# A change to a kernel

A Trainium2 kernel in Tile for eight cores. Each change is traced through the code before it is run; then its result is given, and at the end why.

## The inputs

From the reference program:

~~~python
kernel_name = 'mk_xattn_ffn_d1_seqx_r4_475a6a'
~~~

The reference program's inputs, by name, type and shape, before any split over the cores:

~~~text
x: bfloat16 [2, 512, 512]
ctx_2048: bfloat16 [2, 1024, 512]
L0_xattn_q_w: bfloat16 [512, 512]
L0_xattn_q_b: bfloat16 [512]
L0_xattn_k_w: bfloat16 [512, 512]
L0_xattn_k_b: bfloat16 [512]
L0_xattn_v_w: bfloat16 [512, 512]
L0_xattn_v_b: bfloat16 [512]
L0_xattn_k_img_w: bfloat16 [512, 512]
L0_xattn_k_img_b: bfloat16 [512]
L0_xattn_v_img_w: bfloat16 [512, 512]
L0_xattn_v_img_b: bfloat16 [512]
L0_xattn_o_w: bfloat16 [512, 512]
L0_xattn_o_b: bfloat16 [512]
L0_xattn_norm_q_w: bfloat16 [512]
L0_xattn_norm_k_w: bfloat16 [512]
L0_xattn_norm_k_img_w: bfloat16 [512]
L0_ffn_in_gamma: bfloat16 [512]
L0_ffn_in_beta: bfloat16 [512]
L0_ffn_agg_w: bfloat16 [512, 512]
L0_ffn_agg_b: bfloat16 [512]
L0_ffn_pn_gamma: bfloat16 [512]
L0_ffn_pn_beta: bfloat16 [512]
L0_ffn_d1_w: bfloat16 [512, 2048]
L0_ffn_d1_b: bfloat16 [2048]
L0_ffn_d2_w: bfloat16 [2048, 512]
L0_ffn_d2_b: bfloat16 [512]
L0_ffn_bc_w: bfloat16 [512, 512]
L0_ffn_bc_b: bfloat16 [512]
L0_ffn_gate_w: bfloat16 [512, 512]
L0_ffn_gate_b: bfloat16 [512]
L0_ffn_out_gamma: bfloat16 [512]
L0_ffn_out_beta: bfloat16 [512]
~~~

## The kernel

This version passes the check below.

~~~python
import math
import concourse.bass as bass
from concourse import mybir
from concourse.masks import make_identity
BF = mybir.dt.bfloat16
F32 = mybir.dt.float32
AF = mybir.ActivationFunctionType
ALU = mybir.AluOpType
AX = mybir.AxisListType
A8 = ("core_a", "core_b", "hbm")
A4 = ("core_b", "hbm")
def input_shard_spec():
    s = {"ctx_2048": ("core_a", None, None)}
    for n in ("q", "k", "v", "k_img", "v_img"):
        s[f"L0_xattn_{n}_w"] = (A4, None)
        s[f"L0_xattn_{n}_b"] = (A4,)
    for n in ("q", "k", "k_img"):
        s[f"L0_xattn_norm_{n}_w"] = (A4,)
    s["L0_ffn_d1_w"] = (None, A8)
    s["L0_ffn_d1_b"] = (A8,)
    s["L0_ffn_d2_w"] = (A8, None)
    return s
ERF_P = [-2.72614225801306e-10, 2.77068142495902e-08, -2.10102402082508e-06, -5.69250639462346e-05,
         -7.34990630326855e-04, -2.95459980854025e-03, -1.60960333262415e-02]
ERF_Q = [0.0, 0.0, -1.45660718464996e-05, -2.13374055278905e-04, -1.68282697438203e-03, -7.37332916720468e-03,
         -1.42647390514189e-02]
ORDER = "bbbcbcbbbcbbcbbbbbbcccbbccbbbbbccbbbbbbbcbbcbccbbbcbbbccbcbccbcbbcbcbcccbbbcbccbbcbcbbccbbcbcbbc"
def kernel(tc, ins, outs):
    nc = tc.nc
    V, S, G, T = nc.vector, nc.scalar, nc.gpsimd, nc.tensor
    out = outs[0]
    X = lambda n: ins["L0_xattn_" + n]
    Fn = lambda n: ins["L0_ffn_" + n]
    with tc.sbuf_pool(name="sb", bufs=1) as sb, tc.psum_pool(name="psc", bufs=2) as psc, \
            tc.psum_pool(name="poz", bufs=1) as poz, tc.psum_pool(name="pm", bufs=2) as pm, tc.manual_schedule():
        _n = [0]
        def tl(shape, dt=F32, name=None):
            _n[0] += 1
            return sb.tile(shape, dt, name=(name or "t") + str(_n[0]))
        r_ss = tl([128, 8, 10], F32, "r_ss")
        r_sq = tl([128, 8, 4], F32, "r_sq")
        r_al = tl([128, 8, 1], BF, "r_al")
        rst9 = [tl([128, 9, 8], F32, "rst9") for _ in range(4)]
        r_at = tl([128, 8, 64], BF, "r_at")
        r_fin = tl([128, 8, 512], BF, "r_fin")
        shared = [r_ss, r_sq, r_al, r_at, r_fin]
        pm_i = [0]
        def bank(dt=F32):
            return pm.tile([128, 512 if dt == F32 else 1024], dt, name="m")
        with tc.collective(replica_groups=[list(range(8))], shared_outs=[t[:] for t in shared] + [t[:, 0:8, :] for t in rst9], sems=9) as cc:
            sems = list(cc.sems)
            ctx = tl([128, 8, 512], BF, "ctx")
            csrc = ins["ctx_2048"][0].rearrange("(t p) c -> p t c", p=128)
            wn = {}
            for n in ("k_img", "k", "q", "v_img", "v"):
                wn[n] = tl([128, 512], BF, "w" + n)
            vec = tl([45, 128], BF, "vec")
            row = lambda ap: ap.rearrange("(r f) -> r f", f=128)
            chunked = lambda ap: ap.rearrange("(t p) c -> p t c", p=128)
            one = lambda ap: ap.rearrange("(o f) -> o f", o=1)
            D = nc.sync.dma_start
            ident = tl([128, 128], BF, "ident")
            make_identity(nc, ident[:])
            vecB = tl([2, 128], BF, "vecB")
            vecX = tl([8, 128], BF, "vecX")
            vecQ = tl([4, 128], BF, "vecQ")
            vecV = tl([2, 128], BF, "vecV")
            xs = tl([128, 4, 512], BF, "xs")
            rows = tl([128, 4, 512], BF, "rows")
            for i in range(4):
                V.memset(rows[:, i], 0.0)
            S.dma_start(out=wn["k_img"][:], in_=X("k_img_w")[:, :])
            D(out=ctx[:, 0:2], in_=csrc[:, 0:2])
            S.dma_start(out=wn["k"][:], in_=X("k_w")[:, :])
            D(out=ctx[:, 2:4], in_=csrc[:, 2:4])
            S.dma_start(out=ctx[:, 4:6], in_=csrc[:, 4:6])
            D(out=ctx[:, 6:8], in_=csrc[:, 6:8])
            S.preload_act_table_set("natural_log_exp_and_others")
            for r, ap in enumerate((X("k_b"), X("k_img_b"))):
                G.dma_start(out=vecB[r:r + 1, :], in_=row(ap[:]))
            G.dma_start(out=vecX[:], in_=ins["x"][:, 511, :].rearrange("b (c f) -> b c f", f=128))
            for r, ap in enumerate((X("q_b"), X("norm_q_w"), X("norm_k_w"), X("norm_k_img_w"))):
                G.dma_start(out=vecQ[r:r + 1, :], in_=row(ap[:]))
            for r, ap in enumerate((X("v_b"), X("v_img_b"))):
                G.dma_start(out=vecV[r:r + 1, :], in_=row(ap[:]))
            D(out=wn["q"][:], in_=X("q_w")[:, :])
            bS = nc.sync.partition_id()
            xsrc = ins["x"][bass.ds(bS // 4, 1)].rearrange("o (t p) c -> p (o t) c", p=128)
            D(out=xs[:, 0:2], in_=xsrc[:, 0:2])
            D(out=wn["v_img"][:], in_=X("v_img_w")[:, :])
            D(out=wn["v"][:], in_=X("v_w")[:, :])
            D(out=xs[:, 2:4], in_=xsrc[:, 2:4])
            own = tl([128, 4, 512], BF, "own")
            for i in range(4):
                D(out=own[:, i], in_=X("o_w")[128 * i:128 * i + 128, :])
            for r, ap in ((0, Fn("d1_b")), (2, Fn("in_gamma")), (6, Fn("in_beta")), (10, Fn("agg_b")), (14, Fn("pn_gamma")),
                          (18, Fn("pn_beta")), (22, Fn("d2_b")), (26, X("o_b"))):
                k = ap.shape[0] // 128
                D(out=vec[r:r + k, :], in_=row(ap[:]))
            D(out=rows[0:1, 3, 0:128], in_=one(X("q_b")[:]))
            aggw = tl([128, 4, 512], BF, "aggw")
            for i in range(4):
                D(out=aggw[:, i], in_=Fn("agg_w")[128 * i:128 * i + 128, :])
            d1 = tl([128, 4, 256], BF, "d1")
            for i in range(2):
                D(out=d1[:, 2 * i:2 * i + 2], in_=chunked(Fn("d1_w")[:, :])[:, 2 * i:2 * i + 2])
            d2 = tl([128, 2, 512], BF, "d2")
            for i in range(2):
                D(out=d2[:, 1 * i:1 * i + 1], in_=chunked(Fn("d2_w")[:, :])[:, 1 * i:1 * i + 1])
            for i, ap in enumerate((X("o_b"), Fn("bc_b"), Fn("gate_b"))):
                D(out=rows[0:1, i], in_=one(ap[:]))
            bcw = tl([128, 4, 512], BF, "bcw")
            for i in range(4):
                D(out=bcw[:, i], in_=Fn("bc_w")[128 * i:128 * i + 128, :])
            gw = tl([128, 4, 512], BF, "gw")
            for i in range(4):
                D(out=gw[:, i], in_=Fn("gate_w")[128 * i:128 * i + 128, :])
            xres = tl([128, 512], BF, "xres")
            for b in range(2):
                D(out=xres[64 * b:64 * b + 64, :], in_=ins["x"][b, bass.ds(bS * 64, 64), :])
            og = tl([128, 512], BF, "og")
            D(out=og[:], in_=one(Fn("out_gamma")[:]).broadcast_to([128, 512]))
            ob = tl([128, 512], BF, "ob")
            D(out=ob[:], in_=one(Fn("out_beta")[:]).broadcast_to([128, 512]))
            ones = tl([128, 512], BF, "ones")
            V.memset(ones[:], 1.0)
            bV = V.partition_id()
            mat512 = tl([128, 128], F32, "mat512")
            V.memset(mat512[:], 1.0 / 512.0)
            sq2 = tl([128, 128], F32, "sq2")
            V.memset(sq2[:], math.sqrt(2.0) / 512.0)
            onesm = tl([128, 128], BF, "onesm")
            V.memset(onesm[:], 1.0)
            V.memset(onesm[0:1, :], 0.0)
            ind = tl([128, 4], F32, "ind")
            V.memset(ind[:], 0.0)
            for h in range(4):
                V.memset(ind[32 * h:32 * h + 32, h:h + 1], 1.0)
            eps = tl([128, 2], F32, "eps")
            V.memset(eps[:, 0:1], 1e-6)
            V.memset(eps[:, 1:2], 1e-5)
            mhalf = tl([128, 2], F32, "mhalf")
            V.memset(mhalf[:], -0.5)
            onef = tl([1, 128], F32, "onef")
            V.memset(onef[:], 1.0)
            ep4 = tl([1, 16], F32, "ep4")
            V.memset(ep4[:], 0.0)
            V.memset(ep4[0:1, 2:4], 2e-6)
            msk = tl([128, 9, 4], BF, "msk")
            V.memset(msk[:], 0.0)
            V.memset(msk[:, 2, :], -1e30)
            V.memset(msk[0:1, 2, :], 0.0)
            V.memset(msk[0:1, 3, :], -1e30)
            dm = tl([128, 8], BF, "dm")
            V.memset(dm[:], 0.0)
            vimp = tl([128, 128], BF, "vimp")
            V.memset(vimp[:], 0.0)
            rz = tl([128, 9], F32, "rz")
            V.memset(rz[:], 1.0)
            sD0 = tl([128, 4, 2, 7], F32, "sD0")
            sC = tl([128, 4, 2, 7], F32, "sC")
            wps = bank()
            for _ in range(6):
                T.matmul(wps[:], ones[:, 0:128], ones[:], start=True, stop=True)
            tb = [0]
            def tbank():
                tb[0] += 1
                k = tb[0] % 4
                if k == 1:
                    return poz.tile([128, 1024], BF, name="O")
                if k == 3:
                    return poz.tile([128, 1024], BF, name="Z")
                return bank(BF)
            cpy = {"v": V.tensor_copy, "s": S.copy}
            wT = {}
            def wtrans(n, e):
                ps = tbank()
                for c in range(4):
                    T.transpose(ps[:, 128 * c:128 * c + 128], wn[n][:, 128 * c:128 * c + 128], ident[:])
                wT[n] = tl([128, 4, 128], BF, "wT" + n)
                cpy[e](wT[n][:].rearrange("p a b -> p (a b)"), ps[:, 0:512])
            ctxT = tl([128, 4, 1024], BF, "ctxT")
            def ctrans(p):
                for half in range(2):
                    ps = tbank()
                    for ci in range(2):
                        for t in range(2):
                            c = 2 * half + ci
                            T.transpose(ps[:, 256 * ci + 128 * t:256 * ci + 128 * t + 128], ctx[:, 2 * p + t, 128 * c:128 * c + 128], ident[:])
                    cpy["vs"[half]](ctxT[:, 2 * half:2 * half + 2, 256 * p:256 * p + 256], ps[:, 0:512].rearrange("p (a b) -> p a b", a=2))
            kT = tl([128, 1024], BF, "kT")
            kq = tl([128, 1024], BF, "kq")
            xn = tl([128, 4, 512], BF, "xn")
            bst = tl([128, 4, 6], F32, "bst")
            mv = tl([128, 4, 2], F32, "mv")
            lnt = tl([128, 4], F32, "lnt")
            rx = tl([128, 4], F32, "rx")
            xT = tl([128, 4, 512], BF, "xT")
            def xstats(t0):
                for t in (t0, t0 + 1):
                    V.bn_stats(bst[:, t], xs[:, t])
                for t in (t0, t0 + 1):
                    V.bn_aggr(mv[:, t], bst[:, t])
            def xnorm(t0):
                S.activation(lnt[:, t0:t0 + 2], mv[:, t0:t0 + 2, 1], AF.Ln, bias=eps[:, 1:2])
                S.activation(rx[:, t0:t0 + 2], lnt[:, t0:t0 + 2], AF.Exp, scale=-0.5)
                for t, e in ((t0, V), (t0 + 1, V)):
                    e.tensor_scalar(xn[:, t], xs[:, t], mv[:, t, 0:1], rx[:, t:t + 1], op0=ALU.subtract, op1=ALU.mult)
            def kevac(pp, lo, hi, o, bi):
                n = hi - lo
                V.tensor_scalar(kT[:, lo:hi], pp[:, o:o + n], colB[:, bi:bi + 1], None, op0=ALU.add)
            vv = tl([128, 8, 128], BF, "vv")
            psV = []
            def vproj(hf):
                psV.append(psc.tile([128, 512], F32, name="sc"))
                for t in range(4 * hf, 4 * hf + 4):
                    w = "v_img" if t < 2 else "v"
                    for c in range(4):
                        T.matmul(psV[hf][:, 128 * (t % 4):128 * (t % 4) + 128], ctxT[:, c, 128 * t:128 * t + 128], wT[w][:, c], start=c == 0, stop=c == 3)
            def xbn(t):
                V.bn_stats(bst[:, t], xs[:, t])
            def xag(t0):
                for t in (t0, t0 + 1):
                    V.bn_aggr(mv[:, t], bst[:, t])
                S.activation(lnt[:, t0:t0 + 2], mv[:, t0:t0 + 2, 1], AF.Ln, bias=eps[:, 1:2])
                S.activation(rx[:, t0:t0 + 2], lnt[:, t0:t0 + 2], AF.Exp, scale=-0.5)
            def xap(t):
                V.tensor_scalar(xn[:, t], xs[:, t], mv[:, t, 0:1], rx[:, t:t + 1], op0=ALU.subtract, op1=ALU.mult)
            def warm(ps, k):
                for _ in range(k):
                    T.matmul(ps[:, 0:256], ones[:, 0:128], ones[:, 0:256], start=True, stop=True)
            ix = lambda t: t if t <= 2 else t + 1
            wtrans("k_img", "s")
            ctrans(0)
            wtrans("k", "s")
            ctrans(1)
            wp = psc.tile([128, 1024], F32, name="sc")
            warm(wp, 3)
            ctrans(2)
            def tcol(v, n):
                ps = tbank()
                T.transpose(ps[:, 0:n], v[:], ident[0:n, 0:n])
                col = tl([128, n], F32, "col")
                V.tensor_copy(col[:], ps[:, 0:n])
                return col
            colB = tcol(vecB, 2)
            ctrans(3)
            psA = psc.tile([128, 1024], F32, name="sc")
            for c in range(4):
                T.matmul(psA[:, 0:257], wT["k_img"][:, c], ctxT[:, c, 0:257], start=c == 0, stop=c == 3)
            kevac(psA, 0, 257, 0, 1)
            xbn(0)
            for c in range(4):
                T.matmul(psA[:, 512:767], wT["k"][:, c], ctxT[:, c, 257:512], start=c == 0, stop=c == 3)
            kevac(psA, 257, 512, 512, 0)
            colX = tcol(vecX, 8)
            xl = tl([128, 2, 4], F32, "xl")
            V.tensor_copy(xl[:, 0], colX[:, bass.ds((bV // 4) * 4, 4)])
            V.tensor_tensor(xl[:, 1], xl[:, 0], xl[:, 0], op=ALU.mult)
            xbn(1)
            psB = psc.tile([128, 512], F32, name="sc")
            for c in range(4):
                T.matmul(psB[:], wT["k"][:, c], ctxT[:, c, 512:1024], start=c == 0, stop=c == 3)
            psx = bank()
            T.matmul(psx[:, 0:8], mat512[:], xl[:].rearrange("p a b -> p (a b)"), start=True, stop=True)
            wtrans("q", "s")
            S.activation(kq[:, 0:512], kT[:, 0:512], AF.Square)
            lm = tl([128, 2], F32, "lm")
            V.reduce_sum(lm[:], psx[:, 0:8].rearrange("p (k c) -> p k c", c=4), axis=AX.X)
            lv = tl([128, 1], F32, "lv")
            V.scalar_tensor_tensor(out=lv[:], in0=lm[:, 0:1], scalar=lm[:, 0:1], in1=lm[:, 1:2], op0=ALU.mult, op1=ALU.subtract, reverse1=True)
            S.activation(lv[:], lv[:], AF.Ln, bias=eps[:, 1:2])
            lr = tl([128, 1], F32, "lr")
            S.activation(lr[:], lv[:], AF.Exp, scale=-0.5)
            xag(0)
            V.tensor_scalar(kT[:, 512:1024], psB[:], colB[:, 0:1], None, op0=ALU.add)
            V.tensor_tensor(kq[:, 512:1024], kT[:, 512:1024], kT[:, 512:1024], op=ALU.mult)
            xlb = tl([128, 4], BF, "xlb")
            V.tensor_scalar(xlb[:], xl[:, 0], lm[:, 0:1], lr[:], op0=ALU.subtract, op1=ALU.mult)
            wtrans("v_img", "s")
            wtrans("v", "s")
            colQ = tcol(vecQ, 4)
            pql = bank()
            for c in range(4):
                T.matmul(pql[:, 0:1], wT["q"][:, c], xlb[:, c:c + 1], start=c == 0, stop=c == 3)
            ql = tl([128, 1], F32, "ql")
            V.tensor_tensor(ql[:], pql[:, 0:1], colQ[:, 0:1], op=ALU.add)
            qlq = tl([128, 1], BF, "qlq")
            V.tensor_tensor(qlq[:], ql[:], ql[:], op=ALU.mult)
            pss = bank()
            for t in range(4):
                T.matmul(pss[:, ix(t):ix(t) + 1], kq[:, 128 * t:128 * t + 128], ones[:, 0:1], start=True, stop=True)
            T.matmul(pss[:, 3:4], kq[:, 256:384], ones[:, 0:1], start=True, stop=True)
            for t in range(4, 8):
                T.matmul(pss[:, ix(t):ix(t) + 1], kq[:, 128 * t:128 * t + 128], ones[:, 0:1], start=True, stop=True)
            T.matmul(pss[:, 9:10], ones[:, 0:128], qlq[:], start=True, stop=True)
            ssl = tl([128, 10], F32, "ssl")
            V.tensor_copy(ssl[:], pss[:, 0:10])
            n1 = cc.remote_dma_broadcast_einops(r_ss[:], ssl[:], remote_sem=sems[0], repeat="R p f -> S p R f")
            wqk = tl([128, 2], F32, "wqk")
            for i in range(2):
                V.scalar_tensor_tensor(out=wqk[:, i:i + 1], in0=colQ[:, 1:2], scalar=1.0 / math.sqrt(32.0), in1=colQ[:, 2 + i:3 + i],
                                       op0=ALU.mult, op1=ALU.mult)
            indw = tl([128, 2, 4], F32, "indw")
            for i in range(2):
                V.tensor_scalar(indw[:, i], ind[:], wqk[:, i:i + 1], None, op0=ALU.mult)
            qbd = tl([128, 4], BF, "qbd")
            qbi = tl([128, 4], BF, "qbi")
            V.tensor_scalar(qbd[:], indw[:, 0], ql[:], None, op0=ALU.mult)
            V.tensor_scalar(qbi[:], indw[:, 1], ql[:], None, op0=ALU.mult)
            rs = tl([128, 10], F32, "rs")
            qT = tl([128, 512], BF, "qT")
            qm = tl([128, 4, 512], BF, "qm")
            qmi = tl([128, 4, 512], BF, "qmi")
            oT = tl([128, 4, 512], BF, "oT")
            vb = tl([128, 1], F32, "vb")
            vbb = tl([128, 1], BF, "vbb")
            cols = tl([128, 45], F32, "cols")
            tb2 = [0]
            def obank():
                tb2[0] += 1
                return poz.tile([128, 1024], BF, name="OZ"[tb2[0] % 2])
            def obank32():
                tb2[0] += 1
                return poz.tile([128, 512], F32, name="OZ"[tb2[0] % 2])
            SAFE = 37.0
            aw = tl([128, 8], BF, "aw")
            qsq = tl([128, 512], BF, "qsq")
            thr = tl([8, 1], F32, "thr")
            rsg = tl([128, 9], F32, "rsg")
            flag = tl([1, 1], mybir.dt.int32, "flag")
            fv = {}
            def key_bound0():
                iw = indw[:].rearrange("p a h -> p (a h)")
                V.scalar_tensor_tensor(out=aw[:], in0=iw, scalar=-1.0, in1=iw, op0=ALU.mult, op1=ALU.max)
                ps = obank32()
                for i, t in enumerate((0, 1, 2, 2, 3, 4, 5, 6, 7)):
                    T.matmul(ps[:, 8 * i:8 * i + 8], kq[:, 128 * t:128 * t + 128], aw[:], start=True, stop=True)
                rst = tl([128, 9], F32, "rst")
                V.tensor_tensor(rst[:], rs[:, 0:9], rs[:, 0:9], op=ALU.mult)
                kr = tl([128, 9, 8], F32, "kr")
                V.tensor_tensor(kr[:], ps[:, 0:72].rearrange("p (t c) -> p t c", c=8), rst[:].unsqueeze(2).broadcast_to([128, 9, 8]), op=ALU.mult)
                fv["km"] = km = tl([128, 8], BF, "km")
                V.reduce_max(km[:], kr[:].rearrange("p t c -> p c t"), axis=AX.X)
            def key_bound1():
                ps = obank()
                T.transpose(ps[0:8, 0:128], fv["km"][:], ident[:])
                V.reduce_max(thr[:], ps[0:8, 0:128], axis=AX.X)
                V.tensor_scalar(thr[:], thr[:], 1.0 / SAFE ** 2, 1e-30, op0=ALU.mult, op1=ALU.add)
                V.reciprocal(thr[:], thr[:])
            def query_bound0():
                S.activation(qsq[:], qT[:], AF.Square)
                ps = obank32()
                T.matmul(ps[0:8, :], aw[:], qsq[:], start=True, stop=True)
                qx = tl([8, 1], F32, "qx")
                V.reduce_max(qx[:], ps[0:8, :], axis=AX.X)
                fv["ok"] = ok = tl([8, 128], BF, "ok")
                V.tensor_scalar(ok[:], ones[0:8, 0:128], qx[:], thr[:], op0=ALU.mult, op1=ALU.is_lt)
            def query_bound1():
                ps = obank32()
                T.matmul(ps[:, 0:1], fv["ok"][:], ones[0:8, 0:1], start=True, stop=True)
                V.scalar_tensor_tensor(out=rsg[:], in0=ps[:, 0:1].broadcast_to([128, 9]), scalar=7.5, in1=rs[:, 0:9], op0=ALU.is_ge, op1=ALU.mult)
                V.tensor_scalar(flag[:], ps[0:1, 0:1], 7.5, None, op0=ALU.is_lt)
            def load_flag():
                fv["flag"] = nc.values_load(flag[:], engines=[mybir.EngineType.PE, mybir.EngineType.Activation, mybir.EngineType.DVE],
                                            min_val=0, max_val=1)
            def consts():
                V.memset(sD0[:], 0.0)
                for i, v in enumerate(ERF_P):
                    V.memset(sC[:, :, 0, i:i + 1], v)
                for i, v in enumerate(ERF_Q):
                    V.memset(sC[:, :, 1, i:i + 1], v)
            def queries():
                ps = obank()
                T.transpose(ps[:, 0:2], vecV[:], ident[0:2, 0:2])
                colV = tl([128, 2], F32, "colV")
                V.tensor_copy(colV[:], ps[:, 0:2])
                V.tensor_tensor(vb[:], colV[:, 0:1], colV[:, 1:2], op=ALU.add)
                V.tensor_copy(vbb[:], vb[:])
                xap(0)
                yield
                xap(1)
                yield
                vproj(0)
                yield
                S.copy(vv[:, 0:4].rearrange("p a b -> p (a b)"), psV[0][:])
                yield 1.2
                V.memset(vv[0:1, 2, :], 0.0)
                ps = poz.tile([128, 512], F32, name="O")
                for c in range(4):
                    T.matmul(ps[0:1, 0:128], ctxT[:, c, 256:257], wT["v_img"][:, c], start=c == 0, stop=c == 3)
                V.tensor_copy(vimp[0:1, :], ps[0:1, 0:128])
                yield
                vproj(1)
                yield
                S.copy(vv[:, 4:8].rearrange("p a b -> p (a b)"), psV[1][:])
                yield 1.8
                for c in range(4):
                    ps = obank()
                    for t in range(4):
                        T.transpose(ps[:, 128 * t:128 * t + 128], own[:, t, 128 * c:128 * c + 128], ident[:])
                    cpy["vs"[c % 2]](oT[:, c], ps[:, 0:512])
                    yield
                yield 1.2
                xbn(2)
                yield
                xbn(3)
                yield
                xag(2)
                yield
                xap(2)
                yield
                xap(3)
                yield 2.0
                for c in range(4):
                    ps = obank()
                    for t in range(4):
                        T.transpose(ps[:, 128 * t:128 * t + 128], xn[:, t, 128 * c:128 * c + 128], ident[:])
                    cpy["vs"[c % 2]](xT[:, c], ps[:, 0:512])
                    yield
                yield 1.4
                psq = psc.tile([128, 1024], F32, name="sc")
                pq_ = lambda t: psq[:, 512 * (t // 2) + 128 * (t % 2):512 * (t // 2) + 128 * (t % 2) + 128]
                junk = tl([128, 512], BF, "junk")
                ssq = tl([128, 4], F32, "ssq")
                for t in range(4):
                    o = pq_(t)
                    T.matmul(o, ones[:, 0:128], rows[:, 3, 0:128], start=True, stop=False)
                    for c in range(4):
                        T.matmul(o, xT[:, c, 128 * t:128 * t + 128], wT["q"][:, c], start=False, stop=c == 3)
                    yield
                for t in range(4):
                    S.activation(junk[:, 128 * t:128 * t + 128], pq_(t), AF.Square, accum_out=ssq[:, t:t + 1])
                nq = cc.remote_dma_broadcast_einops(r_sq[:], ssq[:], remote_sem=sems[8], repeat="R p f -> S p R f")
                yield 1.6
                key_bound0()
                yield
                key_bound1()
                yield
                cc.wait_inc(sems[8], nq, acquire=[r_sq[:]])
                sst = tl([128, 4], F32, "sst")
                V.reduce_sum(sst[:], r_sq[:, bass.ds((bV // 4) * 4, 4), :].rearrange("p r t -> p t r"), axis=AX.X)
                rl = tl([128, 4], F32, "rl")
                rq = tl([128, 4], F32, "rq")
                S.activation(rl[:], sst[:], AF.Ln, scale=1.0 / 512.0, bias=eps[:, 0:1])
                S.activation(rq[:], rl[:], AF.Exp, scale=-0.5)
                yield
                qs = tl([128, 4, 128], BF, "qs")
                V.tensor_tensor(qs[:].rearrange("p (a t) d -> p a t d", a=2), psq[:].rearrange("p (a t d) -> p a t d", a=2, d=128)[:, :, 0:2, :],
                                rq[:].rearrange("p (a t) -> p a t", a=2).unsqueeze(3).broadcast_to([128, 2, 2, 128]), op=ALU.mult)
                yield
                ps = obank()
                for t in range(4):
                    T.transpose(ps[:, 128 * t:128 * t + 128], qs[:, t], ident[:])
                V.tensor_copy(qT[:], ps[:, 0:512])
                yield
                query_bound0()
                yield
                for h in range(4):
                    V.tensor_scalar(qmi[:, h], qT[:], indw[:, 1, h:h + 1], None, op0=ALU.mult)
                    if h == 1:
                        query_bound1()
                        yield
                yield
            psO = {}
            aT = {}
            P = {}
            def scores(t, hp):
                ps = psc.tile([128, 1024], F32, name="sc")
                warm(ps, 1)
                for i in range(2):
                    T.matmul(ps[:, 512 * i:512 * i + 512], kT[:, 128 * t:128 * t + 128], (qmi if t < 2 else qm)[:, 2 * hp + i, :], start=True, stop=True)
                if t == 2:
                    for i in range(2):
                        T.matmul(ps[0:1, 512 * i:512 * i + 512], kT[:, 256:257], qmi[:, 2 * hp + i, :], start=True, stop=True)
                p = tl([128, 1024], BF, "P")
                P[t, hp] = p
                return ps, p
            def expo(t, ps, p):
                S.activation(p[:], ps[:], AF.Exp, scale=rsg[:, ix(t):ix(t) + 1])
            def av(t, a, first, last, zz):
                if first and zz == 0:
                    psO[a] = (poz.tile([128, 512], F32, name="O"), poz.tile([128, 512], F32, name="Z"))
                d = psO[a][zz]
                for h in range(4):
                    p = P[t, h // 2][:, 512 * (h % 2):512 * (h % 2) + 512]
                    hs = slice(32 * h, 32 * h + 32)
                    if t == 2 and a == 0:
                        l, rr = (ones[0:1, 0:32] if zz else vimp[0:1, hs]), p[0:1, :]
                    elif zz:
                        l, rr = (onesm if t == 2 else ones)[:, 0:32], p
                    else:
                        l, rr = vv[:, t, hs], p
                    T.matmul(d[hs, :], l, rr, start=first, stop=last, tile_position=(0, 32 * h), skip_group_check=True)
            lazy = []
            def norm_img():
                o, z = psO[0]
                oc = tl([128, 512], F32, "oc")
                zc_ = tl([128, 512], F32, "zc_")
                V.tensor_copy(oc[:], o[:])
                V.tensor_copy(zc_[:], z[:])
                res = tl([128, 512], F32, "aT")
                def part(q):
                    c = slice(128 * q, 128 * q + 128)
                    V.reciprocal(zc_[:, c], zc_[:, c])
                    V.tensor_tensor(res[:, c], oc[:, c], zc_[:, c], op=ALU.mult)
                lazy.extend(lambda q=q: part(q) for q in range(4))
                aT[0] = res
            def norm(a):
                o, z = psO[a]
                lz = tl([128, 512], F32, "lz")
                S.activation(lz[:], z[:], AF.Ln)
                S.activation(lz[:], lz[:], AF.Exp, scale=-1.0)
                res = tl([128, 512], F32, "aT")
                V.tensor_tensor(res[:], o[:], lz[:], op=ALU.mult)
                aT[a] = res
            bc8 = lambda a: a.unsqueeze(1).broadcast_to([128, 4, 2])
            gcol = lambda i: cols[:, i:i + 4].unsqueeze(2).broadcast_to([128, 4, 2])
            sqt = [tl([128, 4, 2, 2], F32, "sqt") for _ in range(2)]
            cs = tl([128, 2], F32, "cs")
            b1 = tl([128, 2], F32, "b1")
            ep = {}
            rsq2 = math.sqrt(0.5)
            def fin_stats(sq, e_mm=True):
                V.scalar_tensor_tensor(out=sq[:, :, 1, :], in0=sq[:, :, 0, :], scalar=math.sqrt(2.0), in1=sq[:, :, 0, :], op0=ALU.mult, op1=ALU.mult)
            def stat_mm(sq):
                ps = bank()
                T.matmul(ps[:, 0:16], onef[:], ep4[:], start=True, stop=False)
                T.matmul(ps[:, 0:16], sq2[:], sq[:].rearrange("p c k b -> p (c k b)"), start=False, stop=True)
                return ps
            def var_of(ps):
                m4 = tl([128, 4], F32, "m4")
                var = tl([128, 2], F32, "var")
                V.reduce_sum(m4[:], ps[:, 0:16].rearrange("p (c k) -> p k c", c=4), axis=AX.X)
                for b in range(2):
                    V.scalar_tensor_tensor(out=var[:, b:b + 1], in0=m4[:, b:b + 1], scalar=m4[:, b:b + 1], in1=m4[:, 2 + b:3 + b],
                                           op0=ALU.mult, op1=ALU.subtract, reverse1=True)
                return m4, var
            def chain():
                psl = bank()
                po = lambda i: psl[:, 4 * i:4 * i + 4]
                T.matmul(psl[:, 0:36], ident[:], msk[:].rearrange("p a b -> p (a b)"), start=True, stop=False)
                for t in range(2):
                    T.matmul(po(t), kT[:, 128 * t:128 * t + 128], qbi[:], start=False, stop=False)
                T.matmul(psl[0:1, 8:12], kT[:, 256:257], qbi[:], start=False, stop=False)
                for t in range(2, 8):
                    T.matmul(po(t + 1), kT[:, 128 * t:128 * t + 128], qbd[:], start=False, stop=t == 7)
                yield 1.2
                cc.wait_inc(sems[0], n1, acquire=[r_ss[:]])
                sst = tl([128, 10], F32, "sst")
                V.reduce_sum(sst[:], r_ss[:, bass.ds((bV // 4) * 4, 4), :].rearrange("p r t -> p t r"), axis=AX.X)
                rl = tl([128, 10], F32, "rl")
                S.activation(rl[:], sst[:], AF.Ln, scale=1.0 / 512.0, bias=eps[:, 0:1])
                S.activation(rs[:], rl[:], AF.Exp, scale=-0.5)
                sl = tl([128, 9, 4], F32, "sl")
                V.scalar_tensor_tensor(out=sl[:], in0=psl[:, 0:36].rearrange("p (t h) -> p t h", h=4), scalar=rs[:, 9:10],
                                       in1=rs[:, 0:9].unsqueeze(2).broadcast_to([128, 9, 4]), op0=ALU.mult, op1=ALU.mult)
                mx = tl([128, 8], BF, "mx")
                for a, sli in enumerate((slice(0, 3), slice(3, 9))):
                    V.reduce_max(mx[:, 4 * a:4 * a + 4], sl[:, sli].rearrange("p t h -> p h t"), axis=AX.X)
                yield 1.3
                psT = bank(BF)
                T.transpose(psT[0:8, 0:128], mx[:], ident[:])
                m8 = tl([8, 1], F32, "m8")
                V.reduce_max(m8[:], psT[0:8, 0:128], axis=AX.X)
                V.tensor_scalar(dm[0:8, :], ident[0:8, 0:8], m8[:], None, op0=ALU.mult)
                yield 0.8
                psM = bank()
                T.matmul(psM[:, 0:8], ones[:, 0:128], dm[:], start=True, stop=True)
                for a, sli in enumerate((slice(0, 3), slice(3, 9))):
                    V.tensor_tensor(sl[:, sli], sl[:, sli], psM[:, 4 * a:4 * a + 4].unsqueeze(1).broadcast_to([128, 3 + 3 * a, 4]), op=ALU.subtract)
                pl = tl([128, 9, 4], BF, "pl")
                S.activation(pl[:], sl[:], AF.Exp)
                yield 1.0
                psa = bank()
                for z in (1, 0):
                    for a, sl_ in enumerate((range(3), range(3, 9))):
                        o = psa[:, 16 * z + 4 * a:16 * z + 4 * a + 4]
                        for i in sl_:
                            l = ones[:, 0:128] if z else vimp[:] if i == 2 else vv[:, i if i < 2 else i - 1]
                            T.matmul(o, l, pl[:, i, :], start=i == sl_[0], stop=i == sl_[-1])
                T.matmul(psa[:, 8:9], ident[:], vbb[:], start=True, stop=True)
                yield 0.5
                rzf = rz[:, 0:8]
                V.reciprocal(rzf, psa[:, 16:24])
                rz3 = rzf.rearrange("p (a h) -> p a h", h=4)
                V.tensor_tensor(rz3, rz3, ind[:].unsqueeze(1).broadcast_to([128, 2, 4]), op=ALU.mult)
                alj = tl([128, 9], F32, "alj")
                al0 = tl([128, 1], F32, "al0")
                V.scalar_tensor_tensor(out=alj[:], in0=psa[:, 0:9], scalar=1.0, in1=rz[:], op0=ALU.mult, op1=ALU.mult, accum_out=al0[:])
                al = tl([128, 1], BF, "al")
                V.tensor_copy(al[:], al0[:])
                n2 = cc.remote_dma_broadcast_einops(r_al[:], al[:], remote_sem=sems[1], repeat="R p f -> S p R f")
                yield 0.3
                psv = bank(BF)
                T.transpose(psv[:, 0:30], vec[0:30, :], ident[0:30, 0:30])
                V.tensor_copy(cols[:, 0:30], psv[:, 0:30])
                base = tl([128, 4, 2], F32, "base")
                V.tensor_tensor(base[:], colX[:].rearrange("p (b c) -> p c b", c=4), gcol(26), op=ALU.add)
                yield 0.2
                consts()
                yield 1.0
                cc.wait_inc(sems[1], n2, acquire=[r_al[:]])
                ps = bank()
                for oc in range(4):
                    for j in range(4):
                        T.matmul(ps[:, 2 * oc:2 * oc + 2], oT[:, j, 128 * oc:128 * oc + 128],
                                 r_al[:].rearrange("p (b j) o -> p j (b o)", j=4)[:, j, :], start=j == 0, stop=j == 3)
                sq = sqt[0]
                V.tensor_tensor(sq[:, :, 0, :], ps[:, 0:8].rearrange("p (c b) -> p c b", b=2), base[:], op=ALU.add)
                fin_stats(sq)
                yield 0.9
                ps = stat_mm(sq)
                yield 0.3
                m4, var = var_of(ps)
                w = tl([128, 2], F32, "w")
                V.tensor_scalar(w[:], var[:], 0.5 * (1 + 1e-6), 1e-11 - 1e-6 * (1 + 1e-6), op0=ALU.mult, op1=ALU.add)
                V.tensor_scalar(w[:], w[:], 1e-11, None, op0=ALU.max)
                r = tl([128, 2], F32, "r")
                G.tensor_tensor(r[:], w[:], mhalf[:], op=ALU.pow)
                m = tl([128, 2], F32, "m")
                V.tensor_scalar(m[:], m4[:, 0:2], rsq2, None, op0=ALU.mult)
                y = tl([128, 4, 2], F32, "y")
                V.tensor_tensor(y[:], sq[:, :, 0, :], bc8(m[:]), op=ALU.subtract)
                V.tensor_tensor(y[:], y[:], gcol(2), op=ALU.mult)
                yb = tl([128, 4, 2], BF, "yb")
                V.tensor_tensor(y[:], y[:], bc8(r[:]), op=ALU.mult)
                V.tensor_tensor(yb[:], y[:], gcol(6), op=ALU.add)
                gb = tl([128, 4, 2], BF, "gb")
                V.tensor_copy(gb[:], cols[:, 14:22].rearrange("p (g c) -> p c g", c=4))
                yield 2.5
                pf = bank()
                for hc in range(2):
                    for c in range(4):
                        T.matmul(pf[:, 2 * hc:2 * hc + 2], d1[:, c, 128 * hc:128 * hc + 128], gb[:, c, :], start=c == 0, stop=c == 3)
                ps = bank()
                for oc in range(4):
                    for c in range(4):
                        T.matmul(ps[:, 2 * oc:2 * oc + 2], aggw[:, c, 128 * oc:128 * oc + 128], yb[:, c, :], start=c == 0, stop=c == 3)
                yield 0.4
                V.tensor_scalar(cs[:], pf[:, 0:4].rearrange("p (h g) -> p g h", g=2)[:, 0], rsq2, None, op0=ALU.mult)
                V.tensor_tensor(b1[:], pf[:, 0:4].rearrange("p (h g) -> p g h", g=2)[:, 1], cols[:, 0:2], op=ALU.add)
                V.tensor_scalar(b1[:], b1[:], rsq2, None, op0=ALU.mult)
                sq = sqt[1]
                V.tensor_tensor(sq[:, :, 0, :], ps[:, 0:8].rearrange("p (c b) -> p c b", b=2), gcol(10), op=ALU.add)
                for s in range(4):
                    tg = tl([128, 4, 2], BF, "tg")
                    fin_stats(sq)
                    V.tensor_tensor(tg[:], sq[:, :, 0, :], gcol(14), op=ALU.mult)
                    yield 1.1 if s == 0 else 0.5
                    ps = stat_mm(sq)
                    pd = bank()
                    for hc in range(2):
                        for c in range(4):
                            T.matmul(pd[:, 2 * hc:2 * hc + 2], d1[:, c, 128 * hc:128 * hc + 128], tg[:, c, :], start=c == 0, stop=c == 3)
                    yield 0.4
                    m4, var = var_of(ps)
                    r = tl([128, 2], F32, "r")
                    G.tensor_tensor(r[:], var[:], mhalf[:], op=ALU.pow)
                    pd3 = pd[:, 0:4].rearrange("p (h b) -> p h b", b=2)
                    pre = tl([128, 2, 2], F32, "pre")
                    for b in range(2):
                        V.scalar_tensor_tensor(out=pre[:, :, b], in0=cs[:], scalar=m4[:, b:b + 1], in1=pd3[:, :, b],
                                               op0=ALU.mult, op1=ALU.subtract, reverse1=True)
                    nxt = rst9[s]
                    V.tensor_tensor(nxt[:, 8, :].rearrange("p (c b) -> p c b", b=2), sq[:, :, 0, :], gcol(22), op=ALU.add)
                    yield 1.2
                    zs = tl([128, 2, 2], F32, "zs")
                    for b in range(2):
                        V.scalar_tensor_tensor(out=zs[:, :, b], in0=pre[:, :, b], scalar=r[:, b:b + 1], in1=b1[:], op0=ALU.mult, op1=ALU.add)
                    zf = zs[:].rearrange("p h b -> p (h b)")
                    zc = tl([128, 4], F32, "zc")
                    V.tensor_scalar(zc[:], zf, 4.0, -4.0, op0=ALU.min, op1=ALU.max)
                    zcb = zc[:].unsqueeze(2).unsqueeze(3).broadcast_to([128, 4, 2, 6])
                    V.tensor_tensor(sD0[:, :, :, 1:7], zcb, zcb, op=ALU.mult)
                    zh = tl([128, 4], F32, "zh")
                    V.tensor_scalar(zh[:], zf, rsq2, None, op0=ALU.mult)
                    pq = tl([128, 4, 2, 7], F32, "pq")
                    fl = lambda a: a.rearrange("p a b c -> p (a b c)")
                    V.tensor_tensor_scan(fl(pq[:]), fl(sD0[:]), fl(sC[:]), 0.0, op0=ALU.mult, op1=ALU.add)
                    rq = tl([128, 4], F32, "rq")
                    V.reciprocal(rq[:], pq[:, :, 1, 6])
                    u = tl([128, 4], F32, "u")
                    V.tensor_tensor(u[:], zc[:], pq[:, :, 0, 6], op=ALU.mult)
                    V.tensor_tensor(u[:], u[:], rq[:], op=ALU.mult)
                    gl = tl([128, 2, 2], BF, "gl")
                    V.scalar_tensor_tensor(out=gl[:].rearrange("p h b -> p (h b)"), in0=u[:], scalar=1.0, in1=zh[:], op0=ALU.add, op1=ALU.mult)
                    yield 3.4
                    ps = bank()
                    for oc in range(4):
                        for hc in range(2):
                            T.matmul(ps[:, 2 * oc:2 * oc + 2], d2[:, hc, 128 * oc:128 * oc + 128], gl[:, hc, :], start=hc == 0, stop=hc == 1)
                    yield 0.4
                    o = tl([128, 8], F32, "po")
                    V.tensor_copy(o[:], ps[:, 0:8])
                    n = cc.remote_dma_broadcast_einops(nxt[:, 0:8, :], o[:], remote_sem=sems[2 + s], repeat="R p f -> S p R f")
                    for _ in range(min(1 + (s == 2), len(lazy))):
                        lazy.pop(0)()
                    yield 1.8
                    cc.wait_inc(sems[2 + s], n, acquire=[nxt[:]])
                    sq = sqt[s % 2]
                    V.reduce_sum(sq[:, :, 0, :], nxt[:].rearrange("p r (c b) -> p c b r", b=2), axis=AX.X)
                thB = tl([128, 4, 2, 64], BF, "thB")
                V.tensor_copy(thB[:], sq[:, :, 0, :].unsqueeze(3).broadcast_to([128, 4, 2, 64]))
                ep["thB"] = thB
            def rowstats(src, e):
                st = tl([128, 6], F32, "st")
                V.bn_stats(st[:], src)
                m = tl([128, 2], F32, "m")
                V.bn_aggr(m[:], st[:])
                r = tl([128, 1], F32, "r")
                V.tensor_scalar(r[:], m[:, 1:2], e, None, op0=ALU.add)
                r2 = tl([128, 1], F32, "r")
                G.tensor_tensor(r2[:], r[:], mhalf[:, 0:1], op=ALU.pow)
                return m, r2
            def guarded(at):
                rr = tl([128, 1024], F32, "rr")
                dg = tl([128, 128], F32, "dg")
                sc = tl([128, 1024], F32, "scs")
                pp = tl([128, 1024], BF, "pp")
                pT = tl([128, 1024], BF, "pT")
                vx = tl([128, 128], BF, "vx")
                st2 = tl([128, 3, 2], F32, "st2")
                V.tensor_tensor(vx[:], vv[:, 2], vimp[:], op=ALU.add)
                parts = ((0, slice(0, 257)), (1, slice(257, 1024)))
                for t in range(8):
                    V.tensor_scalar(dg[:], ident[:], rs[:, ix(t):ix(t) + 1], 512.0, op0=ALU.mult, op1=ALU.mult)
                    ps = psc.tile([128, 512], F32, name="sc")
                    T.matmul(ps[:, 0:128], mat512[:], dg[:], start=True, stop=True)
                    V.tensor_copy(rr[:, 128 * t:128 * t + 128], ps[:, 0:128])
                for h in range(4):
                    hs = slice(32 * h, 32 * h + 32)
                    for qt in range(4):
                        qc = slice(128 * qt, 128 * qt + 128)
                        ps = psc.tile([128, 1024], F32, name="sc")
                        T.matmul(ps[:, 0:257], qmi[:, h, qc], kT[:, 0:257], start=True, stop=True)
                        T.matmul(ps[:, 257:512], qm[:, h, qc], kT[:, 257:512], start=True, stop=True)
                        T.matmul(ps[:, 512:1024], qm[:, h, qc], kT[:, 512:1024], start=True, stop=True)
                        V.tensor_tensor(sc[:], ps[:], rr[:], op=ALU.mult)
                        for a, c in parts:
                            V.reduce_max(st2[:, 0, a:a + 1], sc[:, c], axis=AX.X)
                        V.tensor_scalar(st2[:, 1], st2[:, 0], -1.0, None, op0=ALU.mult)
                        for a, c in parts:
                            S.activation(pp[:, c], sc[:, c], AF.Exp, bias=st2[:, 1, a:a + 1], accum_out=st2[:, 2, a:a + 1])
                        V.reciprocal(st2[:, 2], st2[:, 2])
                        for a, c in parts:
                            V.tensor_scalar(pp[:, c], pp[:, c], st2[:, 2, a:a + 1], None, op0=ALU.mult)
                        pt = poz.tile([128, 1024], BF, name="O")
                        for t in range(8):
                            T.transpose(pt[:, 128 * t:128 * t + 128], pp[:, 128 * t:128 * t + 128], ident[:])
                        V.tensor_copy(pT[:], pt[:])
                        o = poz.tile([128, 512], F32, name="Z")
                        for t in range(8):
                            T.matmul(o[hs, 0:128], vx[:, hs] if t == 2 else vv[:, t, hs], pT[:, 128 * t:128 * t + 128],
                                     start=t == 0, stop=t == 7, tile_position=(0, 32 * h), skip_group_check=True)
                        V.tensor_scalar(at[hs, qc], o[hs, 0:128], vb[hs, :], None, op0=ALU.add)
            def bulk():
                yield from queries()
                units = [(t, hp) for t in range(8) for hp in range(2)]
                pend = []
                for (t, hp) in units:
                    if t == 0:
                        for h in (2 * hp, 2 * hp + 1):
                            V.tensor_scalar(qm[:, h], qT[:], indw[:, 0, h:h + 1], None, op0=ALU.mult)
                    ps, p = scores(t, hp)
                    expo(t, ps, p)
                    if pend:
                        pend.pop(0)()
                    if hp == 1:
                        if t < 2:
                            pend += [lambda t=t: av(t, 0, t == 0, False, 0), lambda t=t: av(t, 0, t == 0, False, 1)]
                        elif t == 2:
                            pend += [lambda: (av(2, 0, False, True, 0), av(2, 0, False, True, 1), norm_img()), lambda: None,
                                     lambda: av(2, 1, True, False, 0), lambda: (av(2, 1, False, False, 1) if False else av(2, 1, True, False, 1))]
                        else:
                            pend += [lambda t=t: av(t, 1, False, t == 7, 0), lambda t=t: av(t, 1, False, t == 7, 1)]
                    yield 1.02
                    if (t, hp) == (5, 0):
                        load_flag()
                        yield
                for f in pend:
                    f()
                for f in lazy:
                    f()
                lazy.clear()
                norm(1)
                at = tl([128, 512], BF, "at")
                V.scalar_tensor_tensor(out=at[:], in0=aT[0][:], scalar=vb[:], in1=aT[1][:], op0=ALU.add, op1=ALU.add)
                with tc.If(fv["flag"] != 0):
                    guarded(at)
                S.preload_act_table_set("sigmoid_and_others")
                n7 = cc.remote_dma_broadcast_einops(r_at[:], at[:].rearrange("p (s f) -> p s f", s=8), remote_sem=sems[6], rearrange="R p S f -> S p R f")
                x1 = psc.tile([128, 512], F32, name="sc")
                ep["x1"] = x1
                for b in range(2):
                    T.matmul(x1[64 * b:64 * b + 64, :], ident[:, 64 * b:64 * b + 64], xres[:], start=True, stop=False,
                             tile_position=(0, 64 * b), skip_group_check=True)
                for b in range(2):
                    T.matmul(x1[64 * b:64 * b + 64, :], ones[:, 0:64], rows[:, 0], start=False, stop=False,
                             tile_position=(0, 64 * b), skip_group_check=True)
                yield 3.5
                cc.wait_inc(sems[6], n7, acquire=[r_at[:]])
                for j in range(4):
                    for b in range(2):
                        T.matmul(x1[64 * b:64 * b + 64, :], r_at[:, 4 * b + j, :], oT[:, j], start=False, stop=j == 3,
                                 tile_position=(0, 64 * b), skip_group_check=True)
                yield
                m, r = rowstats(x1[:], 1e-5)
                yield
                y = tl([128, 512], BF, "y")
                V.tensor_scalar(y[:], x1[:], m[:, 0:1], r[:], op0=ALU.subtract, op1=ALU.mult)
                ep["y"] = y
                yield 3.5
                ps = poz.tile([128, 1024], BF, name="O")
                for c in range(4):
                    T.transpose(ps[:, 128 * c:128 * c + 128], y[:, 128 * c:128 * c + 128], ident[:])
                yT = tl([128, 4, 128], BF, "yT")
                S.copy(yT[:].rearrange("p a b -> p (a b)"), ps[:, 0:512])
                yield 1.0
                pg = poz.tile([128, 512], F32, name="Z")
                T.matmul(pg[:], ones[:, 0:128], rows[:, 2], start=True, stop=False)
                for c in range(4):
                    T.matmul(pg[:], yT[:, c], gw[:, c], start=False, stop=c == 3)
                yield
                gt = tl([128, 512], F32, "gt")
                S.activation(gt[:], pg[:], AF.Sigmoid)
                ep["gt"] = gt
                xb = tl([128, 512], F32, "xb")
                V.tensor_tensor(xb[:], x1[:], ob[:], op=ALU.add)
                ep["xb"] = xb
                pb = psc.tile([128, 1024], F32, name="sc")
                for hf in range(2):
                    T.matmul(pb[:, 512 * hf:512 * hf + 256], ones[:, 0:128], rows[:, 1, 256 * hf:256 * hf + 256], start=True, stop=False)
                ep["pb"] = pb
            ga, gb_ = chain(), bulk()
            for o in ORDER:
                next(ga if o == "c" else gb_, None)
            for g in (gb_, ga):
                for _ in g:
                    pass
            y, gt, xb, pb, thB = ep["y"], ep["gt"], ep["xb"], ep["pb"], ep["thB"]
            st = tl([128, 2, 6], F32, "st")
            for hf in range(2):
                cs_ = slice(256 * hf, 256 * hf + 256)
                for c in range(4):
                    T.matmul(pb[:, 512 * hf:512 * hf + 256], thB[:, c].rearrange("p b t -> p (b t)"), bcw[:, c, cs_], start=False, stop=c == 3)
            for hf in range(2):
                cs_ = slice(256 * hf, 256 * hf + 256)
                V.tensor_tensor(gt[:, cs_], gt[:, cs_], pb[:, 512 * hf:512 * hf + 256], op=ALU.mult)
                V.tensor_tensor(gt[:, cs_], gt[:, cs_], y[:, cs_], op=ALU.add)
                V.bn_stats(st[:, hf], gt[:, cs_])
            m = tl([128, 2], F32, "m")
            V.bn_aggr(m[:], st[:])
            r = tl([128, 1], F32, "r")
            V.tensor_scalar(r[:], m[:, 1:2], 1e-6, None, op0=ALU.add)
            r2 = tl([128, 1], F32, "r")
            G.tensor_tensor(r2[:], r[:], mhalf[:, 0:1], op=ALU.pow)
            V.scalar_tensor_tensor(out=gt[:], in0=gt[:], scalar=m[:, 0:1], in1=og[:], op0=ALU.subtract, op1=ALU.mult)
            fin = tl([128, 512], BF, "fin")
            V.scalar_tensor_tensor(out=fin[:], in0=gt[:], scalar=r2[:], in1=xb[:], op0=ALU.mult, op1=ALU.add)
            n8 = cc.remote_dma_broadcast_einops(r_fin[:], fin[:], remote_sem=sems[7], repeat="R p f -> S p R f")
            cc.wait_inc(sems[7], n8, acquire=[r_fin[:]])
        for b in range(2):
            (nc.sync if b else S).dma_start(out=out[b].rearrange("(r p) f -> p r f", p=64), in_=r_fin[64 * b:64 * b + 64])
~~~

## The check

Each version is built for the chip and then run in the instruction-level simulator with its race detector on. The run must end, and the outputs must be finite and agree with the reference within bounds. A version can fail by a data race, a semaphore race, a deadlock, NaN or inf, wrong values, a read of memory that it has not written, or a refusal by the build. The simulator fills memory that was never written with NaN and refuses most reads of bytes that still belong to an earlier tile. Tile gives a tile its slot at its first write; tiles of one tag take their slots in the order in which the code first writes them, while other ready work may be reordered; a deadlock over slots is found when the kernel is built.

## Change 1, to the kernel above

~~~diff
--- before.py
+++ after.py
@@ -1,5 +1,6 @@
 import math
 import concourse.bass as bass
+from concourse.libnrt import PhysicalAddress, get_dma_mask_from_physical, logical_to_physical_core_id
 from concourse import mybir
 from concourse.masks import make_identity
 BF = mybir.dt.bfloat16
@@ -858,7 +859,14 @@
             V.scalar_tensor_tensor(out=gt[:], in0=gt[:], scalar=m[:, 0:1], in1=og[:], op0=ALU.subtract, op1=ALU.mult)
             fin = tl([128, 512], BF, "fin")
             V.scalar_tensor_tensor(out=fin[:], in0=gt[:], scalar=r2[:], in1=xb[:], op0=ALU.mult, op1=ALU.add)
-            n8 = cc.remote_dma_broadcast_einops(r_fin[:], fin[:], remote_sem=sems[7], repeat="R p f -> S p R f")
-            cc.wait_inc(sems[7], n8, acquire=[r_fin[:]])
+            for arm in tc.SwitchCoreId([mybir.EngineType.Pool], n=512):
+                rank, base = arm.logical % 8, arm.logical - arm.logical % 8
+                phys = [logical_to_physical_core_id(base + k, arm.node_id_4) for k in range(8)]
+                root = PhysicalAddress.from_phys(phys[0], node_id=arm.node_id_4)
+                masks = [get_dma_mask_from_physical(p, phys[0]) for p in phys]
+                cc.remote_dma(r_fin[:, rank, :], fin[:], remote_sem=sems[7], pid=root.pnc, routing_id=root.rid,
+                              dma_engine_mask=masks[rank])
+                if rank == 0:
+                    cc.wait_inc(sems[7], sum(bin(k).count("1") for k in masks), acquire=[r_fin[:]])
         for b in range(2):
             (nc.sync if b else S).dma_start(out=out[b].rearrange("(r p) f -> p r f", p=64), in_=r_fin[64 * b:64 * b + 64])
~~~

### Trace

1. The hunks in order.
 - Hunk 1 imports `PhysicalAddress`, `get_dma_mask_from_physical` and `logical_to_physical_core_id`.
 - Hunk 2 removes the `n8` broadcast of `fin` into `r_fin` on all cores, and the wait on `sems[7]` that every core ran.
 - It adds a Pool-only `tc.SwitchCoreId` with 512 arms. Each arm holds one `cc.remote_dma` into `r_fin[:, rank, :]` at `root`, and the wait only where `rank == 0`.
 - The last `out` loop, on `nc.sync` and `S`, is unchanged. No PSUM bank, pool tag or tile is added.

2. Shapes. `r_fin` is [128, 8, 512] BF, so `r_fin[:, rank, :]` is [128, 512], 1024 bytes per partition. `fin` is [128, 512] BF. For rank 0 the bytes are 0 to 1023, for rank 3 they are 3072 to 4095, and for rank 7 they are 7168 to 8191. The slots are disjoint and cover the 8192 bytes. Both ends are SBUF and the dtypes agree, so no cast arises.

3. Does each sender have its data? `fin` is written by `V.scalar_tensor_tensor(out=fin[:], ...)` before the switch, and the arm reads the same tile. The DVE-to-Pool dependency is visible through `fin`. The preceding Pool work is `G.tensor_tensor(r2[:], ...)`, whose result feeds that DVE instruction. No cycle comes from this.

4. Are the arm numbers right? For logical 0, `rank` is 0 and `base` is 0. For logical 5, `rank` is 5 and `base` is 0. For logical 511, `rank` is 7 and `base` is 504. `phys` has eight entries in each, and `phys[0]` is the group's rank 0. This matches `replica_groups=[list(range(8))]` when a run uses the first eight cores. `masks[rank]` selects the sender's mask toward root.

5. Does the wait reach its count? Root waits for `sum(bin(k).count("1") for k in masks)`, which is the number of selected DMA engines over all eight senders. The Trainium skill's page on DMA says each participating engine posts a strongly ordered +1 after its data, and that only the full count means landed. If the remote form posts one per selected engine, the full sum needs all eight. How `cc.remote_dma` scales its increment is not printed, so this closes only conditionally. `sems[7]` has no other user: the others are 0, 1, 2 to 5, 6 and 8.

6. Is root's final read ordered? Core 0 executes `cc.wait_inc(..., acquire=[r_fin[:]])` in its arm, and the later DMAs read `r_fin[64 * b:64 * b + 64]`. The acquire names the same tile, so Tile has a dependency from the switch to the two output queues. A race on core 0 is not shown by the code.

7. What do cores 1 to 7 read? Take core 3. It sends its `fin` to `root`, which is `phys[0]`, and its condition `rank == 0` is false. The destination expression names `r_fin`, but the bytes written are core 0's copy. Core 7 behaves the same way.

8. Does any other line fill core 3's `r_fin`? Its uses are the allocation `r_fin = tl([128, 8, 512], BF, "r_fin")`, the `shared` list, the new send and wait, and the final output DMA. There is no memset. In the old code the removed `n8` broadcast filled all eight slots on every receiver. That removed write was the only source for cores 1 to 7.

9. Is the final DMA skipped there? `for b in range(2):` stands outside the switch and has no rank test. On core 3 the sync queue reads partitions 64 to 127 and the ScalarE queue, at `b == 0`, reads partitions 0 to 63, each over all eight slots. No arrival can fill them later, because every sender targets `phys[0]`. The simulator fills those bytes with NaN, and the DMA carries them into that core's `out`.

10. Could those outputs be unused? The code computes no per-rank output slice, and the passing form gave each core the full `out`. Whether only core 0's `out` is compared is not printed. If so, and a DMA of unwritten bytes is tolerated, the version could pass.

11. Weighing. The gather's shapes and offsets close, and its count closes on the stated condition. Seven of eight cores read an `r_fin` that nothing wrote on them, on every schedule, and would then publish NaN. The read comes before the bad output, so the forecast is a read of never-written memory. NaN in the output is the neighbouring label, and a pass remains possible only if those cores are disregarded.

Verdict before the run: it reads memory that it has not written, or goes out of bounds (chance of passing: 30 in 100).

### Result

The version read memory that it had not written, or went out of bounds.

~~~text
concourse.bass_interp.WorkerFailure: Worker process crashed during simulation: 2 (exit code 1), 3 (exit code 1), 4 (exit code 1), 5 (exit code 1), 7 (exit code 1), 8 (exit code 1)
Worker 2 raised RuntimeError: Attempt to read data for sbuf tensor r_fin9_116 (id: 14) accessed memory that's uninitialized
(The other workers' errors are in this exception's `raised`, and on stderr.)
~~~

## Trying a fix

Steps 7 to 9 found this fault. Workers 2, 3, 4, 5, 7 and 8 refuse a read of `r_fin9_116`, because all sends target `phys[0]` while every core runs the final `out` loop. A repair must give that loop the send's root condition.

~~~diff
--- before.py
+++ after.py
@@ -869,4 +869,4 @@
                 if rank == 0:
                     cc.wait_inc(sems[7], sum(bin(k).count("1") for k in masks), acquire=[r_fin[:]])
-        for b in range(2):
-            (nc.sync if b else S).dma_start(out=out[b].rearrange("(r p) f -> p r f", p=64), in_=r_fin[64 * b:64 * b + 64])
+                    for b in range(2):
+                        G.dma_start(out=out[b].rearrange("(r p) f -> p r f", p=64), in_=r_fin[64 * b:64 * b + 64])
~~~

Only rank 0 now reads `r_fin`, in the arm that declares its arrival count, and both DMAs use Pool, the one engine of the switch. Cores 1 to 7 no longer touch the unwritten bytes. The main risk is that their `out` stays unwritten: if the check compares every core's output, it fails there. The count over `masks` is also still untested by a finished run. Chance of passing: 50 in 100.

The patched version passed the check.

The run confirms that the read fault is gone and the count over `masks` is met; the patched version was not run on a chip. The patch cures the fault, but cores 1 to 7 now write no `out`, and the two output queues become one on Pool. "A repair must give that loop the send's root condition" is wrong twice: sends to all eight cores would also supply writers, and the rank test is the wait's. The printed message names `r_fin9_116` for worker 2 alone; for workers 3, 4, 5, 7 and 8 it gives only the exit code, and that they refuse the same read follows from the code.

## Why change 1 failed

The rule that decides the case comes from the message and from the check's terms: a core's output DMA may read SBUF only where something has written that core's own copy. Before the change the broadcast with `repeat="R p f -> S p R f"` gave every core's `r_fin` its writer.

`cc.wait_inc` in the rank 0 arm executes nothing, and the join pads the other arms up to its count, so it neither fills nor guards the other cores' buffers. On a chip, the failing version's non-root cores would publish whatever bytes their SBUF held. Whether anyone uses their `out` is not printed, so harm is undecided (not run).

The trace in hindsight. Steps 7 to 9 decided it: the write goes to `phys[0]` and the read has no rank test.

Step 6 is false in "Core 0 executes `cc.wait_inc(..., acquire=[r_fin[:]])`": the call only declares a count, and the later output DMAs wait. Step 1's "the wait on `sems[7]` that every core ran" has the same error. Step 9's "the DMA carries them into that core's `out`" and step 11's "would then publish NaN" do not hold in the simulator: the read itself is refused.

Step 5 rested on the unprinted increment of `cc.remote_dma`; the patched version ended, so in the simulator the count is met. Step 10's doubt is settled for the check: it accepts cores 1 to 7 writing no `out`, but it does not tolerate the output DMA's read of unwritten bytes.

To carry over. When a broadcast is replaced by sends to one root, check each later read of the receive buffer on the other cores: each such read by a DMA, inside a rank test or outside, needs a writer on every core that runs it.
